# A change to a kernel

A Trainium2 kernel in Tile. Each change is traced through the code before it is run; then its result is given, and at the end why.

## The reference

~~~python
import numpy as np
import jax
import jax.numpy as jnp
def _softmax(x, axis=-1):
    return jax.nn.softmax(x, axis=axis)
def _gelu(x):
    return jax.nn.gelu(x, approximate=True)
def _silu(x):
    return jax.nn.silu(x)
def _sigmoid(x):
    return jax.nn.sigmoid(x)
def _layernorm(x, axis=-1, eps=1e-05):
    m = jnp.mean(x, axis=axis, keepdims=True)
    v = jnp.var(x, axis=axis, keepdims=True)
    return (x - m) / jnp.sqrt(v + eps)
def _scatter_add(tgt, idx, src, axis=0):
    return tgt.at[idx].add(src)
def _segment_sum(src, seg, n):
    return jax.ops.segment_sum(src, seg, n)
kernel_name = 'mk_adaln_d1_jaxref_r8_563a82'
def setup_inputs(seed: int=0):
    np.random.seed(seed)
    _w = jnp.asarray
    def _L0_attn_setup():
        import jax, jax.numpy as jnp
        import numpy as np
        D_HEAD = 64
        MASK_FILL = -1000000.0
        key = jax.random.key(seed)
        ks = jax.random.split(key, 5)
        batch, seq, d_model, n_heads, d_head = (4, 256, 128, 16, D_HEAD)
        bound_qkv = float(np.sqrt(6.0 / (d_model + n_heads * d_head)))
        bound_out = float(np.sqrt(6.0 / (d_head + n_heads * d_model)))
        return {'resid': jax.random.normal(ks[0], (batch, seq, d_model), dtype=jnp.float32), 'W_Q': jax.random.uniform(ks[1], (d_model, n_heads, d_head), jnp.float32, -bound_qkv, bound_qkv), 'W_K': jax.random.uniform(ks[2], (d_model, n_heads, d_head), jnp.float32, -bound_qkv, bound_qkv), 'W_V': jax.random.uniform(ks[3], (d_model, n_heads, d_head), jnp.float32, -bound_qkv, bound_qkv), 'W_out': jax.random.uniform(ks[4], (d_head, n_heads, d_model), jnp.float32, -bound_out, bound_out), 'b_out': jnp.zeros((d_model,), dtype=jnp.float32)}
    _L0_attn_in = _L0_attn_setup()
    def _L0_ffn_setup():
        import jax, jax.numpy as jnp
        import numpy as np
        from jax import lax
        D = 128
        H = 512
        E = 8
        TOPK = 2
        key = jax.random.key(seed)
        ks = jax.random.split(key, 7)
        s = 0.02
        return {'x': jax.random.normal(ks[0], (2, 256, D), dtype=jnp.float32), 'W1': jax.random.normal(ks[1], (E, D, H), dtype=jnp.float32) * s, 'b1': jnp.zeros((E, H), dtype=jnp.float32), 'W2': jax.random.normal(ks[2], (E, H, D), dtype=jnp.float32) * s, 'b2': jnp.zeros((E, D), dtype=jnp.float32), 'Wr': jax.random.normal(ks[3], (D, E), dtype=jnp.float32) * s, 'br': jnp.zeros((E,), dtype=jnp.float32)}
    _L0_ffn_in = _L0_ffn_setup()
    _L0_c = _w((lambda *s: np.random.randn(*s).astype(np.float32) * 0.05)(16, 128))
    _L0_wmod = _w((lambda *s: np.random.randn(*s).astype(np.float32) * 0.05)(128, 6 * 128) * 128 ** (-0.5))
    _d = {'L0_attn_resid': _L0_attn_in['resid'], 'L0_attn_W_Q': _L0_attn_in['W_Q'], 'L0_attn_W_K': _L0_attn_in['W_K'], 'L0_attn_W_V': _L0_attn_in['W_V'], 'L0_attn_W_out': _L0_attn_in['W_out'], 'L0_attn_b_out': _L0_attn_in['b_out'], 'L0_ffn_W1': _L0_ffn_in['W1'], 'L0_ffn_b1': _L0_ffn_in['b1'], 'L0_ffn_W2': _L0_ffn_in['W2'], 'L0_ffn_b2': _L0_ffn_in['b2'], 'L0_ffn_Wr': _L0_ffn_in['Wr'], 'L0_ffn_br': _L0_ffn_in['br'], 'L0_c': _L0_c, 'L0_wmod': _L0_wmod}
    _x0 = _d['L0_attn_resid']
    _d['L0_attn_resid'] = jax.random.normal(jax.random.fold_in(jax.random.key(seed), 1), (16, 512, 128), dtype=_x0.dtype)
    del _x0
    return _d
def reference(L0_attn_resid, L0_attn_W_Q, L0_attn_W_K, L0_attn_W_V, L0_attn_W_out, L0_attn_b_out, L0_ffn_W1, L0_ffn_b1, L0_ffn_W2, L0_ffn_b2, L0_ffn_Wr, L0_ffn_br, L0_c, L0_wmod):
    def _L0_attn_ref(resid, W_Q, W_K, W_V, W_out, b_out):
        import jax, jax.numpy as jnp
        import numpy as np
        D_HEAD = 64
        MASK_FILL = -1000000.0
        seq = resid.shape[1]
        d_head = W_Q.shape[-1]
        q = jnp.einsum('bsd,dhk->bshk', resid, W_Q)
        k = jnp.einsum('bsd,dhk->bshk', resid, W_K)
        v = jnp.einsum('bsd,dhk->bshk', resid, W_V)
        scores = jnp.einsum('bqhk,bkhd->bhqd', q, k.astype(q.dtype)) if False else jnp.einsum('bqhc,bshc->bhqs', q, k)
        scores = scores / jnp.sqrt(jnp.asarray(d_head, dtype=scores.dtype))
        causal_mask = jnp.triu(jnp.ones((seq, seq), dtype=bool), k=1)
        scores = jnp.where(causal_mask, MASK_FILL, scores)
        probs = jax.nn.softmax(scores, axis=-1)
        z = jnp.einsum('bhqs,bshc->bqhc', probs, v)
        out = jnp.einsum('bqhc,chd->bqd', z, W_out) + b_out
        return out
    def _L0_ffn_ref(x, W1, b1, W2, b2, Wr, br):
        import jax, jax.numpy as jnp
        import numpy as np
        from jax import lax
        D = 128
        H = 512
        E = 8
        TOPK = 2
        B, S, _ = x.shape
        xf = x.reshape(-1, D)
        logits = xf @ Wr + br
        topv, _ = lax.top_k(logits, TOPK)
        thresh = topv[:, TOPK - 1:TOPK]
        masked = jnp.where(logits >= thresh, logits, -jnp.inf)
        weights = jax.nn.softmax(masked, axis=-1)
        h = jax.nn.gelu(jnp.einsum('td,edh->eth', xf, W1) + b1[:, None, :], approximate=False)
        expert_out = jnp.einsum('eth,ehd->etd', h, W2) + b2[:, None, :]
        out = jnp.einsum('etd,te->td', expert_out, weights)
        return out.reshape(B, S, D)
    x = L0_attn_resid
    mod = (_silu(L0_c) @ L0_wmod).reshape(L0_c.shape[0], 6, 1, -1)
    sa, ca, ga, sb, cb, gb = (mod[:, 0], mod[:, 1], mod[:, 2], mod[:, 3], mod[:, 4], mod[:, 5])
    ga = (2 * (ga >= 0) - 1) * jnp.maximum(jnp.abs(ga), 0.25)
    gb = (2 * (gb >= 0) - 1) * jnp.maximum(jnp.abs(gb), 0.25)
    h = _layernorm(x, axis=-1) * (1 + ca) + sa
    x = x + ga * _L0_attn_ref(h, L0_attn_W_Q, L0_attn_W_K, L0_attn_W_V, L0_attn_W_out, L0_attn_b_out)
    h = _layernorm(x, axis=-1) * (1 + cb) + sb
    x = x + gb * _L0_ffn_ref(h, L0_ffn_W1, L0_ffn_b1, L0_ffn_W2, L0_ffn_b2, L0_ffn_Wr, L0_ffn_br)
    return x
_drawn_inputs = setup_inputs
def setup_inputs(seed=0):
    import zlib
    import numpy as np
    out = dict(_drawn_inputs(seed))
    spreads = {'L0_attn_b_out': (0.0, 0.338),
     'L0_ffn_b1': (0.0, 0.8),
     'L0_ffn_b2': (0.0, 0.487),
     'L0_ffn_br': (0.0, 0.46)}
    factors = {'L0_attn_W_Q': 8.0,
     'L0_attn_W_K': 8.0,
     'L0_attn_W_V': 4.134,
     'L0_attn_W_out': 4.081,
     'L0_ffn_W1': 5.97,
     'L0_ffn_W2': 5.39,
     'L0_ffn_Wr': 3.655}
    for name, (base, spread) in spreads.items():
        noise = np.random.default_rng([zlib.crc32(name.encode()), seed]).standard_normal(out[name].shape)
        drawn = base * np.exp(spread * noise) if base else spread * noise
        out[name] = jnp.asarray(drawn.astype(out[name].dtype))
    for name, factor in factors.items():
        out[name] = (out[name] * factor).astype(out[name].dtype)
    return out
~~~

## The kernel

This version passes the check below. Parts that the changes do not touch are left out, as marked.

~~~python
from contextlib import ExitStack
import concourse.bass as bass
import concourse.tile as tile
from concourse import mybir
from concourse._compat import with_exitstack
from concourse.bass import ts
from concourse.masks import make_causal_mask, make_identity
FP = mybir.dt.float32
I32 = mybir.dt.int32
AF = mybir.ActivationFunctionType
ALU = mybir.AluOpType
AX = mybir.AxisListType
P = 128
# ... lines 14 to 16 left out
def kernel_body(
# ... lines 18 to 33 left out
    out: bass.AP,
):
    nc = tc.nc
    B, S, D = resid.shape
    NH, DH = w_q.shape[1:]
    E, _, HID = w1.shape
    assert D == P and 2 * DH == P and S == 512 and NH == 16 and E == 8
    NT = S // P
    NP = NH // 2
    VH = 2 if NH * DH > 512 else 1
# ... lines 44 to 56 stand in the diff
    work = ctx.enter_context(tc.tile_pool(name="work", bufs=2))
    small = ctx.enter_context(tc.tile_pool(name="small", bufs=3))
    ring = ctx.enter_context(tc.tile_pool(name="ring", bufs=4, space=bass.MemoryType.PSUM))
    def banks(name):
        return ring.tile([P, 2, 512], FP, tag="ring", name=name)
    def bank(name):
        return banks(name)[:, 0, :]
    rt = ctx.enter_context(tc.tile_pool(name="rt", bufs=1))
    dram = ctx.enter_context(tc.tile_pool(name="dram", bufs=1, space=bass.MemoryType.DRAM))
# ... lines 66 to 68 left out
    class Pinned:
        last, free = None, []
        def behind(self, ins, others):
            for other in others:
                tc.add_manual_dep(
# ... lines 74 to 76 left out
                    reason="program order",
                )
        def call(self, name, free, *args, **kw):
            made = getattr(nc.gpsimd, name)(*args, **kw)
            self.behind(made.ins, [self.last] if self.last else [])
            if free:
                self.free.append(made.ins)
            else:
                self.behind(made.ins, self.free)
                self.last, self.free = made.ins, []
            return made
# ... lines 88 to 98 left out
    wmod_sb = work.tile([P, 6, D], FP, tag="pT", name="wmod_sb")
# ... lines 100 to 127 left out
    nc.scalar.activation(sg, c_sb, AF.Exp, scale=-1.0)
# ... lines 129 to 131 left out
    ps = bank("ps_scT")
# ... lines 133 to 135 left out
    ps = bank("ps_mod")
# ... lines 137 to 141 left out
    ps = bank("ps_gate")
# ... lines 143 to 156 left out
    ps = bank("ps_ss")
# ... lines 158 to 163 left out
        ps = bank(f"ps_{name}_{b}")
# ... lines 165 to 171 left out
    def gate_a(b):
        copy = gate_rows(b, 0, "ga")
        evictions.append(lambda: gates.update({b: copy()}))
    ps = bank("ps_b1")
    nc.tensor.transpose(ps[:, : E * NHC], b1_sb, ident[: E * NHC, : E * NHC])
# ... lines 177 to 186 stand in the diff
        for k in range(NHC):
            nc.sync.dma_start(
                out=wall[:, HID + k * D : HID + (k + 1) * D].rearrange("(e p) d -> e p d", p=P),
                in_=w2[:, k * P : (k + 1) * P, :],
            )
        nc.sync.dma_start(
            out=wall[:, HID + NHC * D : HID + NHC * D + D].rearrange("(e p) d -> e p d", p=P),
            in_=b2.unsqueeze(1).to_broadcast([E, P, D]),
        )
        nc.sync.dma_start(
            out=wall[:, ROWW - NHC :].rearrange("(e p) k -> p e k", p=P),
            in_=b1T.rearrange("p (e k) -> p e k", k=NHC),
# ... lines 199 to 206 stand in the diff
    nc.gpsimd.affine_select(
        out=after, in_=after, pattern=[[-1, P]], base=0, channel_multiplier=1,
        compare_op=ALU.is_ge, fill=1.0,
# ... lines 210 to 225 stand in the diff
        x = x_tiles[b]
        n = f"{b}_{which}"
        st = small.tile([P, NT, nc.vector.BN_STATS_DIM], FP, tag="st", name=f"st_{n}", bufs=2)
        mv = small.tile([P, NT, nc.vector.BN_AGGR_DIM], FP, tag="mv", name=f"mv_{n}", bufs=2)
        for t in range(NT):
            nc.vector.bn_stats(out=st[:, t, :], in_=x[:, t, :])
            nc.vector.bn_aggr(out=mv[:, t, :], in_=st[:, t, :])
        rstd = small.tile([P, NT], FP, tag="rstd", name=f"rstd_{n}", bufs=2)
        nc.vector.tensor_scalar_add(rstd, mv[:, :, 1], EPS)
        xn = work.tile([P, NT, D], FP, tag="xn", name=f"xn_{n}")
        xn_tiles[b, which] = (xn, mv, rstd)
    def deviation(b, which):
        _, _, rstd = xn_tiles[b, which]
# ... lines 239 to 245 left out
    def transposed(b, hT):
        xn, _, _ = xn_tiles.pop((b, 0))
        ps = bank(f"ps_hT_{b}")
# ... lines 249 to 254 left out
    def modulation_rows(b):
        ps = bank(f"ps_row_{b}")
        nc.tensor.matmul(ps[:, : 2 * D], ident[:, b : b + 1].to_broadcast([P, P]), shift_scale, start=True, stop=True)
        row = small.tile([P, 2 * D], FP, tag="row", name=f"row_{b}", bufs=2)
# ... lines 259 to 261 left out
    h2_rows = {b: dram.tile([S, D], FP, name=f"h2_rows_{b}") for b in range(B)}
# ... lines 263 to 265 left out
    def kept(a):
        return a.rearrange("(p t) d -> p t d", p=P)
    offs = {}
    def offset(b):
        _, mv, rstd = xn_tiles[b, 1]
        offs[b] = small.tile([P, NT], FP, tag="off", name=f"off_{b}", bufs=2)
        nc.vector.scalar_tensor_tensor(offs[b], mv[:, :, 0], -1.0, rstd, ALU.mult, ALU.mult)
    def second_norm(b):
        x = x_tiles[b]
        xn, _, rstd = xn_tiles.pop((b, 1))
        row = row_tiles.pop(b)
        off = offs.pop(b)
# ... lines 278 to 281 left out
        full = [P, NT, D]
# ... lines 283 to 287 left out
    hT1 = {}
# ... lines 289 to 294 left out
        ps = banks(f"ps_qk_{b}_{n}")
        nc.tensor.matmul(ps[:, 0, :], wq_sb[:, ts(n, P)], hT1[b], start=True, stop=True)
        nc.tensor.matmul(ps[:, 1, :], wk_sb[:, ts(n, P)], hT1[b], start=True, stop=True)
        qk = work.tile([P, 2, S], FP, tag="qk", name=f"qk_{b}_{n}")
# ... lines 299 to 304 left out
        ps = banks(f"ps_v_{b}_{vh}_{half_of}")
# ... lines 306 to 313 left out
        qk = qk_tiles[b, n]
        ps = banks(f"sc_{b}_{n}_{tiles[0]}")
        width = sum((i + 1) * P for i in tiles)
        p = work.tile([P, 2, width], FP, tag=f"p_{tiles[0]}", name=f"p_{b}_{n}_{tiles[0]}")
        off = 0
# ... lines 319 to 329 left out
        ps, p, r = p_tiles[b, n, i]
# ... lines 331 to 346 left out
        _, p, r = p_tiles[b, n, i]
        nmax, den, _ = stats[b, n, i]
# ... lines 349 to 353 left out
        _, p, r = p_tiles[b, n, i]
        _, den, rden = stats.pop((b, n, i))
# ... lines 356 to 360 left out
            pT_tiles[b, n] = work.tile([P, 2, NT, S], FP, tag="pT", name=f"pT_{b}_{n}")
        pT = pT_tiles[b, n]
        ps = banks(f"ps_pT_{b}_{n}_{tiles[0]}")
        copies = []
        off = 0
# ... lines 366 to 383 left out
        v, pT = v_tiles[b, n // (NP // VH)], pT_tiles.pop((b, n))
        col = n % (NP // VH) * P
        ps = bank(f"ps_z_{b}_{n}")
# ... lines 387 to 398 left out
    def attend(cur, prev, nxt, first=(), middle=(), last=()):
# ... lines 400 to 438 left out
        ps = bank(f"ps_o_{b}_{half_of}")
# ... lines 440 to 452 left out
        ps = attn_out.pop((b, half_of))
# ... lines 454 to 460 left out
    def attended(b):
        x = x_tiles[b]
        ga = gates.pop(b)
        o = attn_sum.pop(b)
        gpsimd.tensor_tensor(o, o, ga.unsqueeze(1).to_broadcast([P, NT, D]), ALU.mult)
        gpsimd.tensor_tensor(x, x, o, ALU.add)
    logit_banks = {}
    def logits(b):
        ps = bank(f"ps_r_{b}")
# ... lines 470 to 494 stand in the diff
        for t in range(NT):
            nc.vector.max(top[:, t, :], lg[:, t, :])
        nc.vector.tensor_tensor(wt, lg, top[:, :, 0:1].to_broadcast(full), ALU.subtract)
        nc.scalar.activation(wt, wt, AF.Exp)
        nc.vector.tensor_tensor(sel, lg, top[:, :, 1:2].to_broadcast(full), ALU.is_ge)
        nc.vector.tensor_mul(wt, wt, sel)
        nc.vector.tensor_reduce(den, wt, AX.X, ALU.add)
        nc.vector.reciprocal(den, den)
        nc.vector.tensor_tensor(wt, wt, den.unsqueeze(2).to_broadcast(full), ALU.mult)
    def first_hT(b):
        hT1[b] = work.tile([P, S], FP, tag="hT1", name=f"hT1_{b}")
# ... lines 506 to 508 left out
        ps = bank(f"ps_hT2_{b}")
# ... lines 510 to 521 left out
    def finishing(b):
        return [
# ... lines 524 to 529 left out
            lambda: layernorm(b, 1),
            lambda: deviation(b, 1),
            lambda: offset(b),
            lambda: second_norm(b),
            lambda: second_hT(b),
# ... lines 535 to 672 stand in the diff
    def weight_block(k):
        blocks[k] = work.tile([P, 3, ROWW], FP, tag="pT", name=f"wexp_{k}")
        for j in range(3):
            if 3 * k + j < len(TILES):
                g, s = TILES[3 * k + j]
                row = nc.values_load(
                    groups[g].rows_of[0:1, s : s + 1],
                    engines=(ET.SP,),
                    min_val=0,
                    max_val=(E - 1) * P,
                    skip_runtime_bounds_check_because="the expert's number is clamped",
                )
                nc.sync.dma_start(out=blocks[k][:, j, :], in_=wall[bass.ds(row, P), :])
    def slot_weights(k):
# ... lines 687 to 716 stand in the diff
            nc.scalar.activation(
                hid[:, j, :], parts[j], AF.Gelu, bias=wts[:, ROWW - NHC + j : ROWW - NHC + j + 1]
            )
        return hid
# ... lines 721 to 729 stand in the diff
                    hid[:, j, ts(c, P)],
                    wts[:, HID + j * D : HID + (j + 1) * D],
                    start=(j == 0),
# ... lines 733 to 748 stand in the diff
                out=ys[g],
                out_offset=bass.IndirectOffsetOnAxis(ap=to_rows[k][:, c : c + 1], axis=0),
                in_=y_blocks[k // YB][:, k % YB, c, :],
                in_offset=None,
# ... lines 753 to 760 stand in the diff
        hid = {}
        for k in range(n + 1):
            if k % 2 == 0 and k + 6 < n:
                slot_load(k + 6)
            if k < n:
                hid[k] = slot_hidden(k, hT.pop(k))
            if k + 1 < n:
                hT[k + 1] = slot_rows(k + 1)
            if k > 1:
                slot_send(k - 2)
            if k > 0:
                slot_out(k - 1, hid.pop(k - 1))
            if k % 3 == 0 and 0 < k and k + 3 < n:
                weight_block(k // 3 + 1)
# ... lines 775 to 804 stand in the diff
        e = 3 * len(dense_blocks)
        m = min(3, E - e)
        if m <= 0:
            return
        wts = work.tile([P, 3, ROWW], FP, tag="pT", name=f"dense_w_{e}_{len(blocks)}")
        for j in range(m):
            nc.sync.dma_start(out=wts[:, j, :], in_=wall[(e + j) * P : (e + j + 1) * P, :])
        dense_blocks.append(wts)
    def dense_hidden(e, wts, hT):
        halves = []
        for k in range(0, NHC, 2):
            hid = work.tile([P, 2, S], FP, tag=("qk", "p_3")[k // 2], name=f"dense_hid_{e}_{k}")
# ... lines 817 to 820 left out
            for j in range(2):
                at = ROWW - NHC + k + j
# ... lines 823 to 825 left out
        ps = bank(f"ps_de_{e}")
# ... lines 827 to 847 left out
    def dense(b, hT, x, wt):
        gb = gate_rows(b, 1, "gb")()
        y = work.tile([P, NT, D], FP, tag="o", name=f"dense_y_{b}", bufs=1)
        nc.vector.memset(y, 0.0)
        hid = {}
        while len(dense_blocks) < 2:
            dense_block()
        for e in range(E + 1):
            if e < E:
                hid[e] = dense_hidden(e, dense_blocks[e // 3][:, e % 3, :], hT)
            if e > 0:
                dense_out(e - 1, dense_blocks[(e - 1) // 3][:, (e - 1) % 3, :], hid.pop(e - 1), wt, y)
            if e and e % 3 == 0:
                dense_block()
            yield
        dense_blocks.clear()
        nc.vector.tensor_tensor(y, y, gb.unsqueeze(1).to_broadcast([P, NT, D]), ALU.mult)
        nc.vector.tensor_tensor(y, y, x, ALU.add)
        nc.sync.dma_start(out=in_rows(out[b]), in_=y)
    def dense_rest(b):
        h = work.tile([P, NT, D], FP, tag="hT1", name=f"rest_h_{b}")
        nc.sync.dma_start(out=h, in_=kept(h2_rows[b]))
        x = work.tile([P, NT, D], FP, tag="x", name=f"rest_x_{b}", bufs=3)
        nc.sync.dma_start(out=x, in_=in_rows(out[b]))
        hT = work.tile([P, S], FP, tag="hT2", name=f"rest_hT_{b}", bufs=1)
        ps = bank(f"ps_rest_{b}")
# ... lines 874 to 883 stand in the diff
                return
    for part in starting(0):
# ... lines 886 to 892 stand in the diff
        nxt = pairs[at + 1] if at + 1 < len(pairs) else None
        first, middle, last = [], [], []
        if n == 0 and b + 1 < B and b + 1 not in x_tiles:
            load_x(b + 1)
        if (b, n) == (0, 2):
            lay_out()
        if b + 1 < B:
            ln, dev, norm, hT, v0, v1 = starting(b + 1)
            middle += {2: [ln]}.get(n, [])
            last += {2: [dev], 4: [norm]}.get(n, [])
            first += {5: [hT], 6: [v0], 7: [v1]}.get(n, [])
        if n in (0, 4):
            first.append(lambda b=b, n=n: project_v(b, 1, n // 4))
        if b:
            ga, o0, o1, add0, add1, row, ln, dev, off, norm, hT, lg, wt = finishing(b - 1)
# ... lines 908 to 970 stand in the diff
    some = const.tile([P, 1], I32, name="some")
    nc.vector.tensor_copy(some, ps[:, 0:1])
    with tc.If(nc.values_load(some[0:1, 0:1], min_val=0, max_val=P) > 0):
        for b in range(B):
            dense_rest(b)
# ... lines 976 to 991 left out
_OUTS = [((16, 512, 128), "float32")]
def kernel(**inputs):
# ... lines 994 to 1000 left out
    for name in _INS:
        a = _np.ascontiguousarray(inputs[name])
        arrays[f"in_{name}_dram"] = a
        args.append(nc.dram_tensor(f"in_{name}_dram", a.shape, _mybir.dt.from_np(a.dtype), kind="ExternalInput").ap())
    for i, (shape, dtype) in enumerate(_OUTS):
        dt = _mybir.dt.from_np(_np.dtype(dtype))
        args.append(nc.dram_tensor(f"out_{i}_dram", shape, dt, kind="ExternalOutput").ap())
# ... lines 1008 to 1010 left out
    got = tuple(r.results[0][f"out_{i}_dram"] for i in range(len(_OUTS)))
    return got[0]
~~~

## The check

Each version is built for the chip and then run in the instruction-level simulator with its race detector on. The run must end, and the outputs must be finite and agree with the reference within bounds. A version can fail by a data race, a semaphore race, a deadlock, NaN or inf, wrong values, a read of memory that it has not written, or a refusal by the build. The simulator fills memory that was never written with NaN and refuses most reads of bytes that still belong to an earlier tile. Tile gives a tile its slot at its first write; tiles of one tag take their slots in the order in which the code first writes them, while other ready work may be reordered; a deadlock over slots is found when the kernel is built.

## Change 1, to the kernel above

~~~diff
--- before.py
+++ after.py
@@ -44,13 +44,15 @@
     VW = NH * DH // VH
     NHC = HID // P
     LAST = B - 1
-    GROUPS = [list(range(0, 11)), list(range(11, B))]
+    GROUPS = [list(range(0, B - 2)), [B - 2, B - 1]]
     GROUP_OF = {b: g for g, members in enumerate(GROUPS) for b in members}
-    TT = 256
-    C = TT // P
+    TT = [256, 128]
+    C = [n // P for n in TT]
     NO_ROW = 1 << 24
-    GT = [len(members) * NT for members in GROUPS]
-    NST = [2 * n * P // TT + E - 1 for n in GT]
+    def tiles_after(g, elements):
+        return 2 * elements * S // TT[g] + E - 1
+    NST = [tiles_after(g, len(members)) for g, members in enumerate(GROUPS)]
+    FRESH = [S // n for n in TT]
     ROWW = HID + NHC * D + D + NHC
     QSCALE = 1.0 / float(DH) ** 0.5
     const = ctx.enter_context(tc.tile_pool(name="const", bufs=1))
@@ -177,10 +179,10 @@
     b1T = const.tile([P, E * NHC], FP, name="b1T")
     nc.vector.tensor_copy(b1T, ps[:, : E * NHC])
     wall = dram.tile([E * P, ROWW], FP, name="wall")
-    empty = const.tile([P, C, D + 1], FP, name="empty")
+    empty = const.tile([P, max(C), D + 1], FP, name="empty")
     nc.gpsimd.memset(empty, 0.0)
     nc.gpsimd.memset(empty.bitcast(I32)[:, :, D : D + 1], NO_ROW)
-    hs = [dram.tile([NST[g] * TT, D + 1], FP, name=f"hs_{g}") for g in range(len(GROUPS))]
+    hs = [dram.tile([NST[g] * TT[g], D + 1], FP, name=f"hs_{g}") for g in range(len(GROUPS))]
     ys = [dram.tile([2 * len(members) * S, D], FP, name=f"ys_{g}") for g, members in enumerate(GROUPS)]
     def lay_out():
         nc.sync.dma_start(out=wall[:, :HID], in_=w1.rearrange("e d h -> (e d) h"))
@@ -199,8 +201,11 @@
         )
         for g in range(len(GROUPS)):
             nc.sync.dma_start(
-                out=hs[g].rearrange("(s p c) d -> p s (c d)", p=P, c=C),
-                in_=empty.rearrange("p c d -> p (c d)").unsqueeze(1).to_broadcast([P, NST[g], C * (D + 1)]),
+                out=hs[g].rearrange("(s p c) d -> p s (c d)", p=P, c=C[g]),
+                in_=empty[:, : C[g], :]
+                .rearrange("p c d -> p (c d)")
+                .unsqueeze(1)
+                .to_broadcast([P, NST[g], C[g] * (D + 1)]),
             )
     after = const.tile([P, P], FP, name="after")
     nc.gpsimd.memset(after, 0.0)
@@ -210,16 +215,16 @@
     )
     ones = const.tile([P, P], FP, name="ones")
     nc.gpsimd.memset(ones, 1.0)
-    full_tiles = [n * P // TT for n in GT]
-    tile_rows = const.tile([P, max(full_tiles)], FP, name="tile_rows")
-    nc.gpsimd.iota(tile_rows, pattern=[[TT, max(full_tiles)]], base=0, channel_multiplier=0,
-                   allow_small_or_imprecise_dtypes=True)
-    slot_no = const.tile([P, max(NST)], FP, name="slot_no")
-    nc.gpsimd.iota(slot_no, pattern=[[1, max(NST)]], base=0, channel_multiplier=0,
-                   allow_small_or_imprecise_dtypes=True)
-    part_no = const.tile([P, 1], FP, name="part_no")
-    nc.gpsimd.iota(part_no, pattern=[[0, 1]], base=0, channel_multiplier=1,
-                   allow_small_or_imprecise_dtypes=True)
+    tile_rows = [const.tile([P, NST[g]], FP, name=f"tile_rows_{g}") for g in range(len(GROUPS))]
+    for g in range(len(GROUPS)):
+        nc.gpsimd.iota(tile_rows[g], pattern=[[TT[g], NST[g]]], base=0, channel_multiplier=0,
+                       allow_small_or_imprecise_dtypes=True)
+    over_e = const.tile([P, NT, E], FP, name="over_e")
+    nc.gpsimd.memset(over_e, 1.0)
+    nc.gpsimd.memset(over_e[:, :, 0:1], 0.0)
+    over_t = const.tile([P, E, NT + 1], FP, name="over_t")
+    nc.gpsimd.memset(over_t, 1.0)
+    nc.gpsimd.memset(over_t[:, :, 0:1], 0.0)
     xn_tiles = {}
     evictions = []
     def layernorm(b, which):
@@ -470,25 +475,16 @@
         for t in range(NT):
             nc.tensor.matmul(ps[:, ts(t, E)], hT2[b][:, ts(t, P)], wr_sb, start=True, stop=True)
         logit_banks[b] = ps
-    most = const.tile([P, 1], FP, name="most")
-    nc.vector.memset(most, 0.0)
-    class Group:
-        def __init__(self, g, tiles):
-            self.wt = rt.tile([P, tiles, E], FP, tag="wt", name=f"wt_{g}")
-            self.sel = rt.tile([P, tiles, E], FP, tag="sel", name=f"sel_{g}")
-            self.more = rt.tile([P, tiles, E], FP, tag=f"more_{g}", name=f"more_{g}")
-    groups = {}
+    more = const.tile([P, B * NT, E], FP, name="more")
+    weight = const.tile([P, 2, B * NT], FP, name="weight")
+    chosen_by = {}
     def weights(b):
         ps = logit_banks.pop(b)
         lg = small.tile([P, NT, E], FP, tag="lg", name=f"lg_{b}", bufs=2)
         top = small.tile([P, NT, 8], FP, tag="top", name=f"top_{b}", bufs=2)
         den = small.tile([P, NT], FP, tag="rd", name=f"rd_{b}", bufs=2)
-        g = GROUP_OF[b]
-        if g not in groups:
-            groups[g] = Group(g, GT[g])
-        at = b - GROUPS[g][0]
-        at = slice(at * NT, (at + 1) * NT)
-        wt, sel = groups[g].wt[:, at, :], groups[g].sel[:, at, :]
+        wt, sel = (small.tile([P, NT, E], FP, tag=what, name=f"{what}_{b}", bufs=2) for what in ("wt", "sel"))
+        chosen_by[b] = wt, sel
         full = [P, NT, E]
         ps3 = ps[:, : NT * E].rearrange("p (t e) -> p t e", e=E)
         nc.vector.tensor_tensor(lg, ps3, br_sb.unsqueeze(1).to_broadcast(full), ALU.add)
@@ -535,138 +531,152 @@
             lambda: logits(b),
             lambda: weights(b),
         ]
-    def route(g):
-        G, gt, nst = groups[g], GT[g], NST[g]
-        wt, sel = G.wt, G.sel
-        full = [P, gt, E]
-        def tmp(name):
-            return rt.tile([P, gt, E], FP, tag=name, name=f"{name}_{g}")
-        nth, nth2 = tmp("nth"), tmp("nth2")
-        src, dst = sel, nth
-        for step in (1, 2, 4):
-            nc.vector.tensor_copy(dst[:, :, :step], src[:, :, :step])
-            nc.vector.tensor_tensor(dst[:, :, step:], src[:, :, step:], src[:, :, : E - step], ALU.add)
-            src, dst = dst, (nth2 if dst is nth else nth)
-        nth = src
+    class Group:
+        def __init__(self, g):
+            def state(name, shape):
+                t = rt.tile(shape, FP, tag=f"{name}_{g}", name=f"{name}_{g}")
+                nc.vector.memset(t, 0.0)
+                return t
+            self.counts = state("counts", [P, E, NT + 1])
+            self.held = state("held", [P, E])
+            self.shift = state("shift", [P, E])
+            self.fresh = state("fresh", [P, E + 1])
+            self.expert = state("expert", [P, NST[g]])
+    groups = {}
+    slots_of = {}
+    def route(b):
+        g = GROUP_OF[b]
+        at = slice(b * NT, (b + 1) * NT)
+        full, both = [P, NT, E], [P, 2, NT, E]
+        def tmp(name, shape, dtype=FP, bufs=1):
+            return rt.tile(shape, dtype, tag=name, name=f"{name}_{b}", bufs=bufs)
+        kept_tiles = {}
+        def choose():
+            if g not in groups:
+                groups[g] = Group(g)
+            wt, sel = chosen_by[b]
+            nth = tmp("nth", full)
+            flat = "p t e -> p (t e)"
+            nc.vector.tensor_tensor_scan(
+                nth.rearrange(flat), over_e.rearrange(flat), sel.rearrange(flat), 0.0, ALU.mult, ALU.add
+            )
+            chosen = kept_tiles["chosen"] = tmp("chosen", both, bufs=2)
+            for r in range(2):
+                nc.vector.scalar_tensor_tensor(chosen[:, r], nth, 1.0 + r, sel, ALU.is_equal, ALU.mult)
+            nc.vector.scalar_tensor_tensor(more[:, at, :], nth, 2.0, wt, ALU.is_gt, ALU.mult)
+            two = kept_tiles["two"] = tmp("two", full)
+            nc.vector.tensor_tensor(two, chosen[:, 0], chosen[:, 1], ALU.add)
+        def count():
+            ps = kept_tiles["ps"] = bank(f"ps_count_{b}")
+            flat = kept_tiles["two"].rearrange("p t e -> p (t e)")
+            for k, m in enumerate((after, ones)):
+                nc.tensor.matmul(ps[:, k * NT * E : (k + 1) * NT * E], m, flat, start=True, stop=True)
+        def rank():
+            G = groups[g]
+            before, whole = (
+                kept_tiles["ps"][:, k * NT * E : (k + 1) * NT * E].rearrange("p (t e) -> p t e", e=E)
+                for k in range(2)
+            )
+            nc.vector.tensor_copy(G.counts[:, :, 1:], whole.rearrange("p t e -> p e t"))
+            upto = kept_tiles["upto"] = tmp("upto", [P, E, NT + 1])
+            flat = "p e t -> p (e t)"
+            nc.vector.tensor_tensor_scan(
+                upto.rearrange(flat), over_t.rearrange(flat), G.counts.rearrange(flat), 0.0, ALU.mult, ALU.add
+            )
+            pos = kept_tiles["pos"] = tmp("pos", full)
+            nc.vector.tensor_tensor(pos, before, upto[:, :, :NT].rearrange("p e t -> p t e"), ALU.add)
+        def extend():
+            G = groups[g]
+            now = kept_tiles["upto"][:, :, NT]
+            lack = tmp("lack", [P, E])
+            nc.vector.tensor_tensor(lack, now, G.held, ALU.subtract)
+            need = tmp(f"need_{g}", [P, E, FRESH[g]])
+            wide = [P, E, FRESH[g]]
+            nc.vector.tensor_tensor(
+                need,
+                lack.unsqueeze(2).to_broadcast(wide),
+                tile_rows[g][:, : FRESH[g]].unsqueeze(1).to_broadcast(wide),
+                ALU.is_gt,
+            )
+            new = G.fresh[:, 1:]
+            nc.vector.tensor_reduce(new, need, AX.X, ALU.add)
+            nc.vector.tensor_scalar_mul(new, new, float(TT[g]))
+            ends = kept_tiles["ends"] = tmp("ends", [P, E + 1])
+            nc.vector.tensor_tensor_scan(ends, ones[:, : E + 1], G.fresh, 0.0, ALU.mult, ALU.add)
+            to_new = kept_tiles["to_new"] = tmp("to_new", [P, E])
+            nc.vector.tensor_tensor(to_new, ends[:, :E], G.held, ALU.subtract)
+            back = kept_tiles["back"] = tmp("back", [P, E])
+            nc.vector.tensor_tensor(back, G.shift, to_new, ALU.subtract)
+        def place():
+            G = groups[g]
+            pos = kept_tiles["pos"]
+            room = tmp("room", full)
+            nc.vector.tensor_tensor(room, pos, G.held.unsqueeze(1).to_broadcast(full), ALU.is_lt)
+            nc.vector.tensor_tensor(room, room, kept_tiles["back"].unsqueeze(1).to_broadcast(full), ALU.mult)
+            nc.vector.tensor_tensor(pos, pos, kept_tiles["to_new"].unsqueeze(1).to_broadcast(full), ALU.add)
+            nc.vector.tensor_tensor(pos, pos, room, ALU.add)
+        def pick():
+            wt, _ = chosen_by.pop(b)
+            chosen = kept_tiles["chosen"]
+            part = tmp("part", both)
+            nc.vector.tensor_tensor(part, chosen, kept_tiles["pos"].unsqueeze(1).to_broadcast(both), ALU.mult)
+            where = tmp("where", [P, 2, NT])
+            nc.vector.tensor_reduce(where, part, AX.X, ALU.add)
+            slots_of[b] = tmp("slot", [P, 2, NT], I32, bufs=2)
+            nc.vector.tensor_copy(slots_of[b], where)
+            nc.vector.tensor_tensor(part, chosen, wt.unsqueeze(1).to_broadcast(both), ALU.mult)
+            nc.vector.tensor_reduce(weight[:, :, at], part, AX.X, ALU.add)
+        def carry_on():
+            G = groups[g]
+            ends, new = kept_tiles["ends"], G.fresh[:, 1:]
+            past = tmp(f"past_{g}", [P, NST[g], E])
+            wide = [P, NST[g], E]
+            nc.vector.tensor_tensor(
+                past,
+                tile_rows[g].unsqueeze(2).to_broadcast(wide),
+                ends[:, 1:].unsqueeze(1).to_broadcast(wide),
+                ALU.is_ge,
+            )
+            add = tmp(f"add_{g}", [P, NST[g]])
+            nc.vector.tensor_reduce(add, past[:, :, : E - 1], AX.X, ALU.add)
+            nc.vector.tensor_tensor(G.expert, G.expert, add, ALU.add)
+            nc.vector.scalar_tensor_tensor(
+                G.expert, past[:, :, E - 1], 1.0 - E, G.expert, ALU.mult, ALU.add
+            )
+            moved = tmp("moved", [P, E])
+            nc.vector.scalar_tensor_tensor(moved, new, 0.0, kept_tiles["back"], ALU.is_gt, ALU.mult)
+            nc.vector.tensor_tensor(G.shift, G.shift, moved, ALU.subtract)
+            nc.vector.tensor_tensor(G.held, G.held, new, ALU.add)
+            nc.vector.tensor_copy(G.counts[:, :, 0:1], kept_tiles["upto"][:, :, NT:])
+            nc.vector.tensor_copy(G.fresh[:, 0:1], ends[:, E:])
+            if b == GROUPS[g][-1]:
+                G.rows_of = rt.tile([P, NST[g]], I32, tag=f"rows_of_{g}", name=f"rows_of_{g}")
+                nc.vector.tensor_scalar_mul(G.rows_of, G.expert, float(P))
+        return [choose, count, rank, extend, place, pick, carry_on]
+    def scattering(b):
+        g = GROUP_OF[b]
+        rows = [work.tile([P, NT, D + 1], FP, tag="rows", name=f"rows_{b}_{r}") for r in range(2)]
+        for r in range(2):
+            nc.sync.dma_start(out=rows[r][:, :, :D], in_=kept(h2_rows[b]))
         yield
-        first, second = tmp("first"), tmp("second")
-        nc.vector.scalar_tensor_tensor(first, nth, 1.0, sel, ALU.is_equal, ALU.mult)
-        nc.vector.scalar_tensor_tensor(second, nth, 2.0, sel, ALU.is_equal, ALU.mult)
-        nc.vector.scalar_tensor_tensor(G.more, nth, 2.0, wt, ALU.is_gt, ALU.mult)
-        any_more = rt.tile([P, 1], FP, tag="any_more", name=f"any_more_{g}")
-        nc.vector.tensor_reduce(any_more, G.more.rearrange("p t e -> p (t e)"), AX.X, ALU.max)
-        nc.vector.tensor_max(most, most, any_more)
-        yield
-        two, pos = nth, dst
-        nc.vector.tensor_tensor(two, first, second, ALU.add)
-        flat = two.rearrange("p t e -> p (t e)")
-        yield
-        ps = banks(f"ps_count_{g}")
-        ps_before, ps_all = ps[:, 0, :], ps[:, 1, :]
-        nc.tensor.matmul(ps_before[:, : gt * E], after, flat, start=True, stop=True)
-        nc.tensor.matmul(ps_all[:, : gt * E], ones, flat, start=True, stop=True)
-        carry = rt.tile([P, E, gt], FP, tag="carry", name=f"carry_{g}")
-        nc.vector.memset(carry, 1.0)
-        nc.vector.memset(carry[:, :, 0:1], 0.0)
-        carry = carry.rearrange("p e t -> p (e t)")
-        tot = rt.tile([P, E, gt], FP, tag="tot", name=f"tot_{g}")
-        nc.vector.tensor_copy(tot, ps_all[:, : gt * E].rearrange("p (t e) -> p e t", e=E))
-        yield
-        upto = rt.tile([P, E, gt], FP, tag="upto", name=f"upto_{g}")
-        nc.vector.tensor_tensor_scan(
-            upto.rearrange("p e t -> p (e t)"),
-            carry,
-            tot.rearrange("p e t -> p (e t)"),
-            0.0,
-            ALU.mult,
-            ALU.add,
-        )
-        yield
-        need = rt.tile([P, E, full_tiles[g]], FP, tag="need", name=f"need_{g}")
-        wide = [P, E, full_tiles[g]]
-        nc.vector.tensor_tensor(
-            need,
-            upto[:, :, gt - 1 : gt].to_broadcast(wide),
-            tile_rows[:, : full_tiles[g]].unsqueeze(1).to_broadcast(wide),
-            ALU.is_gt,
-        )
-        tiles_of = rt.tile([P, E], FP, tag="tiles_of", name=f"tiles_of_{g}")
-        nc.vector.tensor_reduce(tiles_of, need, AX.X, ALU.add)
-        end = rt.tile([P, E], FP, tag="end", name=f"end_{g}")
-        nc.vector.tensor_tensor_scan(end, ones[:, :E], tiles_of, 0.0, ALU.mult, ALU.add)
-        yield
-        past = rt.tile([P, nst, E], FP, tag="past", name=f"past_{g}")
-        wide = [P, nst, E]
-        nc.vector.tensor_tensor(
-            past,
-            slot_no[:, :nst].unsqueeze(2).to_broadcast(wide),
-            end.unsqueeze(1).to_broadcast(wide),
-            ALU.is_ge,
-        )
-        expert = rt.tile([P, nst], FP, tag="expert", name=f"expert_{g}")
-        nc.vector.tensor_reduce(expert, past, AX.X, ALU.add)
-        yield
-        nc.vector.tensor_scalar(expert, expert, float(E - 1), float(P), ALU.min, ALU.mult)
-        G.rows_of = rt.tile([P, nst], I32, tag=f"rows_of_{g}", name=f"rows_of_{g}")
-        nc.vector.tensor_tensor(G.rows_of, expert, part_no.to_broadcast([P, nst]), ALU.add)
-        yield
-        start = rt.tile([P, E], FP, tag="start", name=f"start_{g}")
-        nc.vector.tensor_tensor(start, end, tiles_of, ALU.subtract)
-        nc.vector.tensor_scalar_mul(start, start, float(TT))
-        nc.vector.tensor_tensor(upto, upto, tot, ALU.subtract)
-        nc.vector.tensor_tensor(upto, upto, start.unsqueeze(2).to_broadcast([P, E, gt]), ALU.add)
-        yield
-        nc.vector.tensor_tensor(
-            pos,
-            ps_before[:, : gt * E].rearrange("p (t e) -> p t e", e=E),
-            upto.rearrange("p e t -> p t e"),
-            ALU.add,
-        )
-        G.slot = rt.tile([P, 2, gt], I32, tag="slot", name=f"slot_{g}", bufs=2)
-        G.weight = rt.tile([P, 2, gt], FP, tag="weight", name=f"weight_{g}", bufs=2)
-        slot = rt.tile([P, 2, gt], FP, tag="slotf", name=f"slotf_{g}")
-        for r, chosen in enumerate((first, second)):
-            nc.vector.tensor_tensor(two, pos, chosen, ALU.mult)
-            nc.vector.tensor_reduce(slot[:, r, :], two, AX.X, ALU.add)
-            nc.vector.tensor_tensor(two, wt, chosen, ALU.mult)
-            nc.vector.tensor_reduce(G.weight[:, r, :], two, AX.X, ALU.add)
-            yield
-        nc.vector.tensor_copy(G.slot, slot)
-        G.routed = True
-    def scattering(g):
-        G = groups[g]
-        rows = {}
-        todo = [(b, r) for b in GROUPS[g] for r in range(2)]
-        def load(b, r):
-            rows[b, r] = work.tile([P, NT, D + 1], FP, tag="rows", name=f"rows_{b}_{r}")
-            nc.sync.dma_start(out=rows[b, r][:, :, :D], in_=kept(h2_rows[b]))
-        def number(b, r):
+        for r in range(2):
             gpsimd.iota(
-                rows[b, r].bitcast(I32)[:, :, D],
+                rows[r].bitcast(I32)[:, :, D],
                 pattern=[[1, NT]],
                 base=((b - GROUPS[g][0]) * 2 + r) * S,
                 channel_multiplier=NT,
             )
-        def send(b, r, t):
-            i = (b - GROUPS[g][0]) * NT + t
-            ins = gpsimd.call(
-                "indirect_dma_start",
-                True,
-                out=hs[g],
-                out_offset=bass.IndirectOffsetOnAxis(ap=G.slot[:, r, i : i + 1], axis=0),
-                in_=rows[b, r][:, t, :],
-                in_offset=None,
-            )
-            tc.declare_no_dep(ins.ins, group=f"scatter_{g}", reason="rows of their own")
-            tc.add_to_no_dep_group(f"scatter_{g}", ins.ins)
-        load(*todo[0])
-        for k, (b, r) in enumerate(todo):
             for t in range(NT):
-                if t == 0:
-                    number(b, r)
-                if t == 2 and k + 1 < len(todo):
-                    load(*todo[k + 1])
-                send(b, r, t)
+                ins = gpsimd.call(
+                    "indirect_dma_start",
+                    True,
+                    out=hs[g],
+                    out_offset=bass.IndirectOffsetOnAxis(ap=slots_of[b][:, r, t : t + 1], axis=0),
+                    in_=rows[r][:, t, :],
+                    in_offset=None,
+                )
+                tc.declare_no_dep(ins.ins, group=f"scatter_{g}", reason="rows of their own")
+                tc.add_to_no_dep_group(f"scatter_{g}", ins.ins)
                 yield
     TILES = [(g, s) for g in range(len(GROUPS)) for s in range(NST[g])]
     blocks = {}
@@ -687,30 +697,32 @@
         return blocks[k // 3][:, k % 3, :]
     row_blocks = {}
     def slot_load(k):
-        row_blocks[k] = work.tile([P, 2, C, D + 1], FP, tag=("p_2", "p_1")[k // 2 % 2], name=f"hrow_{k}")
+        row_blocks[k] = work.tile([P, 2, max(C), D + 1], FP, tag=("p_2", "p_1")[k // 2 % 2], name=f"hrow_{k}")
         for j in range(2):
             if k + j < len(TILES):
                 g, s = TILES[k + j]
                 nc.sync.dma_start(
-                    out=row_blocks[k][:, j],
-                    in_=hs[g][s * TT : (s + 1) * TT, :].rearrange("(p c) d -> p c d", c=C),
+                    out=row_blocks[k][:, j, : C[g]],
+                    in_=hs[g][s * TT[g] : (s + 1) * TT[g], :].rearrange("(p c) d -> p c d", c=C[g]),
                 )
     to_rows = {}
     def slot_rows(k):
+        g, _ = TILES[k]
         h = row_blocks[k // 2 * 2][:, k % 2]
         ps = bank(f"ps_hs_{k}")
-        for c in range(C):
+        for c in range(C[g]):
             nc.tensor.transpose(ps[:, ts(c, P)], h[:, c, :D], ident)
-        hT = work.tile([P, TT], FP, tag="hT1", name=f"hsT_{k}")
-        nc.vector.tensor_copy(hT, ps[:, :TT])
-        to_rows[k] = small.tile([P, C], I32, tag="to_rows", name=f"to_rows_{k}", bufs=6)
-        nc.vector.tensor_copy(to_rows[k], h.bitcast(I32)[:, :, D])
+        hT = work.tile([P, TT[g]], FP, tag="hT1", name=f"hsT_{k}")
+        nc.vector.tensor_copy(hT, ps[:, : TT[g]])
+        to_rows[k] = small.tile([P, C[g]], I32, tag="to_rows", name=f"to_rows_{k}", bufs=16)
+        nc.vector.tensor_copy(to_rows[k], h.bitcast(I32)[:, : C[g], D])
         return hT
     def slot_hidden(k, hT):
+        n = TT[TILES[k][0]]
         wts = slot_weights(k)
-        hid = work.tile([P, NHC, TT], FP, tag="p_3", name=f"hid_{k}")
+        hid = work.tile([P, NHC, n], FP, tag="p_3", name=f"hid_{k}")
         ps = banks(f"ps_h_{k}")
-        parts = [ps[:, j // 2, j % 2 * TT : (j % 2 + 1) * TT] for j in range(NHC)]
+        parts = [ps[:, j // 2, j % 2 * n : (j % 2 + 1) * n] for j in range(NHC)]
         for j in range(NHC):
             nc.tensor.matmul(parts[j], wts[:, ts(j, P)], hT, start=True, stop=True)
         for j in range(NHC):
@@ -721,9 +733,10 @@
     y_blocks = {}
     YB = 4
     def slot_out(k, hid):
+        n = C[TILES[k][0]]
         wts = slot_weights(k)
         ps = bank(f"ps_e_{k}")
-        for c in range(C):
+        for c in range(n):
             for j in range(NHC):
                 nc.tensor.matmul(
                     ps[:, ts(c, D)],
@@ -733,16 +746,19 @@
                     stop=(j == NHC - 1),
                 )
         if k % YB == 0:
-            y_blocks[k // YB] = work.tile([P, YB, C, D], FP, tag="qk", name=f"yrow_{k // YB}")
+            y_blocks[k // YB] = work.tile([P, YB, max(C), D], FP, tag="qk", name=f"yrow_{k // YB}")
         nc.vector.tensor_tensor(
-            y_blocks[k // YB][:, k % YB],
-            ps[:, : C * D].rearrange("p (c d) -> p c d", d=D),
-            wts[:, HID + NHC * D : HID + NHC * D + D].unsqueeze(1).to_broadcast([P, C, D]),
+            y_blocks[k // YB][:, k % YB, :n],
+            ps[:, : n * D].rearrange("p (c d) -> p c d", d=D),
+            wts[:, HID + NHC * D : HID + NHC * D + D].unsqueeze(1).to_broadcast([P, n, D]),
             ALU.add,
         )
+    sent = {}
+    fetched_by = []
     def slot_send(k):
         g, _ = TILES[k]
-        for c in range(C):
+        sent[k] = []
+        for c in range(C[g]):
             ins = gpsimd.call(
                 "indirect_dma_start",
                 True,
@@ -753,8 +769,11 @@
                 bounds_check=2 * len(GROUPS[g]) * S - 1,
                 oob_is_err=False,
             )
+            sent[k].append(ins.ins)
             tc.declare_no_dep(ins.ins, group=f"result_{g}", reason="rows of their own")
             tc.add_to_no_dep_group(f"result_{g}", ins.ins)
+            for fetch_ins in fetched_by:
+                tc.declare_no_dep(ins.ins, fetch_ins, reason="rows of elements that are complete")
     def slots():
         n = len(TILES)
         hT = {0: slot_rows(0)}
@@ -775,30 +794,34 @@
             yield k
         slot_send(n - 1)
     got_tiles = {}
-    def fetch(b, tag):
+    def fetch(b):
         g = GROUP_OF[b]
         i = b - GROUPS[g][0]
         x = work.tile([P, NT, D], FP, tag="zT", name=f"x2_{b}", bufs=NP + 2)
         nc.sync.dma_start(out=x, in_=kept(x_rows[b]))
-        got = work.tile([P, 2, NT, D], FP, tag=tag, name=f"got_{b}")
-        nc.sync.dma_start(
-            out=got, in_=ys[g][2 * i * S : 2 * (i + 1) * S, :].rearrange("(r p t) d -> p r t d", r=2, p=P)
-        )
+        got = work.tile([P, 2, NT, D], FP, tag="v", name=f"got_{b}")
+        rows = ys[g][2 * i * S : 2 * (i + 1) * S, :].rearrange("(r p t) d -> p r t d", r=2, p=P)
+        if g == 0:
+            ins = gpsimd.dma_start(out=got, in_=rows).ins
+            for k in range(tiles_after(0, i + 1), len(TILES)):
+                for late in sent.get(k, ()):
+                    tc.declare_no_dep(ins, late, reason="rows of elements that are not complete")
+            fetched_by.append(ins)
+        else:
+            nc.sync.dma_start(out=got, in_=rows)
         got_tiles[b] = x, got
-    def combine(b, adder):
+    def combine(b):
         x, got = got_tiles.pop(b)
-        g = GROUP_OF[b]
-        G = groups[g]
         gb = gate_rows(b, 1, "gb")()
         y = work.tile([P, NT, D], FP, tag="zT", name=f"y_{b}", bufs=NP + 2)
         for t in range(NT):
-            i = (b - GROUPS[g][0]) * NT + t
-            nc.scalar.activation(y[:, t, :], got[:, 0, t, :], AF.Identity, scale=G.weight[:, 0, i : i + 1])
+            i = b * NT + t
+            nc.scalar.activation(y[:, t, :], got[:, 0, t, :], AF.Identity, scale=weight[:, 0, i : i + 1])
             nc.vector.scalar_tensor_tensor(
-                y[:, t, :], got[:, 1, t, :], G.weight[:, 1, i : i + 1], y[:, t, :], ALU.mult, ALU.add
+                y[:, t, :], got[:, 1, t, :], weight[:, 1, i : i + 1], y[:, t, :], ALU.mult, ALU.add
             )
         nc.vector.tensor_tensor(y, y, gb.unsqueeze(1).to_broadcast([P, NT, D]), ALU.mult)
-        adder.tensor_tensor(y, y, x, ALU.add)
+        (gpsimd if b == LAST - 1 else nc.vector).tensor_tensor(y, y, x, ALU.add)
         nc.sync.dma_start(out=in_rows(out[b]), in_=y)
     dense_blocks = []
     def dense_block():
@@ -874,10 +897,10 @@
         for t in range(NT):
             nc.tensor.transpose(ps[:, ts(t, P)], h[:, t, :], ident)
         nc.scalar.copy(hT, ps)
-        g = GROUP_OF[b]
-        at = (b - GROUPS[g][0]) * NT
-        for _ in dense(b, hT, x, groups[g].more[:, at : at + NT, :]):
+        for _ in dense(b, hT, x, more[:, b * NT : (b + 1) * NT, :]):
             pass
+    routes = {}
+    scatters = []
     def take(tasks, n):
         for _ in range(n):
             if next(tasks, tasks) is tasks:
@@ -886,7 +909,6 @@
         part()
     project_qk(0, 0)
     evict()
-    routing = scattered = iter(())
     pairs = [(b, n) for b in range(B) for n in range(NP)]
     for at, (b, n) in enumerate(pairs):
         prev = pairs[at - 1] if at else None
@@ -908,63 +930,62 @@
             first += {0: [ga], 1: [o0], 2: [o1], 3: [row], 5: [hT], 6: [lg]}.get(n, [])
             middle += {3: [ln], 4: [off]}.get(n, [])
             last += {1: [add0], 2: [add1], 3: [dev], 4: [norm], 6: [wt]}.get(n, [])
-            for g, members in enumerate(GROUPS):
-                if b - 1 == members[-1] and n == 7:
-                    routing = route(g)
-                    if g == 0:
-                        scattered = scattering(g)
-        middle.append(lambda: take(routing, 1))
-        last.append(lambda: take(routing, 1))
-        if 0 in groups and hasattr(groups[0], "routed") and n not in (2, 4):
-            last.append(lambda n=n: take(scattered, 3 if n == 3 else 5))
+        if n == 7 and b:
+            routes[b - 1] = route(b - 1)
+            last.append(routes[b - 1].pop(0))
+        if b > 1:
+            parts = routes[b - 2]
+            if n == 0:
+                first.append(parts.pop(0))
+            if n in (0, 1, 2, 3, 5):
+                last.append(parts.pop(0))
+            if n == 3:
+                last.append(lambda b=b: scatters.append(scattering(b - 2)) or next(scatters[-1]))
+            if n > 4:
+                last.append(lambda: take(scatters[-1], 3))
         if at == len(pairs) - 1:
-            take(scattered, 1000)
-            slot_load(0)
-            slot_load(2)
+            first.append(lambda: take(scatters[-1], 10))
         attend((b, n), prev, nxt, first, middle, last)
     weight_block(0)
+    slot_load(0)
+    slot_load(2)
     attend(None, pairs[-1], None)
     slot_load(4)
     ends = finishing(LAST)
     for _ in range(5):
         ends.pop(0)()
         evict()
-    ends.insert(5, lambda: None)
-    scattered = None
-    ready = list(GROUPS[0])
-    fetched = []
+    row, ln, dev, off, norm, hT, lg, wt = ends
+    steps = {0: [row, ln], 1: [dev], 2: [off, norm], 4: [hT], 5: [lg], 6: [wt]}
+    for k, part in enumerate(routes[LAST - 1]):
+        steps.setdefault(max(k - 1, 0), []).append(part)
+    routes[LAST] = route(LAST)
+    for k, part in enumerate(routes[LAST]):
+        steps.setdefault(7 + k, []).append(part)
     for at in slots():
         evict()
         if at == 0:
             weight_block(1)
-        if ends:
-            ends.pop(0)()
-            if at == 0 or at == 2:
-                ends.pop(0)()
-            if not ends:
-                routing = route(1)
-        else:
-            take(routing, 2)
-        if hasattr(groups[1], "routed") and at < NST[0]:
-            if scattered is None:
-                scattered = scattering(1)
-            take(scattered, 2)
-        if at == NST[0] - 8:
-            take(scattered, 1000)
-        if at >= NST[0] + 4 and at % 2 == 0:
-            if len(fetched) > 1:
-                combine(fetched.pop(0), nc.vector)
-            if ready:
-                fetched.append(ready.pop(0))
-                fetch(fetched[-1], "v")
-    for b in fetched:
-        combine(b, nc.vector)
-    for k, b in enumerate(GROUPS[1]):
-        fetch(b, ("v", "pT")[k % 2])
-        if k:
-            combine(GROUPS[1][k - 1], gpsimd)
-    combine(LAST, gpsimd)
+        for part in steps.pop(at, ()):
+            part()
+        if at in (6, 14):
+            scatters.append(scattering(LAST - 1 if at == 6 else LAST))
+            next(scatters[-1])
+        if at > 6 and at not in (14, 15):
+            take(scatters[-1], 1)
+        b, part = divmod(at - tiles_after(0, 1) - 4, S * 2 // TT[0])
+        if 0 <= b < len(GROUPS[0]):
+            if part == 0:
+                fetch(b)
+            if part == 3:
+                combine(b)
+    for b in GROUPS[1]:
+        fetch(b)
+    for b in GROUPS[1]:
+        combine(b)
     in_order.__exit__(None, None, None)
+    most = small.tile([P, 1], FP, tag="rd", name="most", bufs=2)
+    nc.vector.tensor_reduce(most, more.rearrange("p t e -> p (t e)"), AX.X, ALU.max)
     nc.vector.tensor_scalar(most, most, 0.0, None, ALU.is_gt)
     ps = bank("ps_most")
     nc.tensor.matmul(ps[:, 0:1], ones, most, start=True, stop=True)
~~~

### Trace

1. The diff, in order.
   - Constants: GROUPS becomes 14 + 2 elements; TT = [256, 128]; C = [2, 1]; NST = `tiles_after`; FRESH = [2, 4].
   - `hs` and the fill in `lay_out` are sized per group, `empty` by `max(C)`.
   - `tile_rows` is per group, `over_e` and `over_t` are new, and `slot_no` and `part_no` go.
   - `more` and `weight` become const tiles; `wt` and `sel` are small tiles per element.
   - `route(b)` works per element, with carried state in `Group`.
   - `scattering(b)` works per element: tag "rows", 2 loads, 8 indirect sends into `hs[g]`.
   - The `slot_*` functions take sizes per group; `to_rows` gets bufs=16; `sent` and `fetched_by` lift dependencies.
   - `fetch` uses a gpsimd DMA for group 0; `combine` reads the const `weight`.
   - The main loop and the slot loop get new schedules; `most` moves to the end in tag "rd".

2. Sizes. NST[0] = 2·14·512/256 + 7 = 63. NST[1] = 2·2·512/128 + 7 = 23. TILES holds 86. Summed over 8 experts, ceil(n_e/TT) is at most total/TT + 7, so allocation fits. `empty[:, :1, :]` for group 1 is 129 words, matching C·(D+1). The fill covers both tensors.

3. Does the running rank place rows correctly? `over_t` is 0 at the head of each expert, so `upto[e,0]` is the carried count and `upto[e,t]` is that count plus the first t column blocks. `pos = before + upto[:, :, :NT]` is an exclusive rank. One element adds at most 512 rows to an expert, so `lack` needs at most 2 tiles of 256 or 4 of 128, which is FRESH. `ends[:E]` is where an expert's new tiles start. A rank below `held` gets pos + to_new + shift − to_new = pos + shift, the old tile; the others get pos − held + start. `moved` sets `shift` to `to_new` only where `new > 0`. This closes.

4. Is the expert of each tile right? A tile in expert e's new range passes e of the first seven ends. A tile past all ends gets 7 − 7 = 0, and an older tile gets 0. `rows_of = expert·128` lacks the partition number, but `values_load` reads partition 0 only, where that number was 0. The largest value is 896, inside `max_val`.

5. Are the new operands legal? `rank` reads one PSUM input (`before`) and one SBUF input (`upto`). The count matmuls write 32 columns each at 0 and 32 of one bank, each start and stop, so nothing accumulates across them. No gpsimd operation gets a PSUM operand.

6. Main-loop routing. `routes[b-1]` is built at n=7 and `choose` is popped. Six parts remain: `count` and `rank` at n=0, then `extend` 1, `place` 2, `pick` 3, `carry_on` 5. `scattering(b-2)` starts at n=3 after `pick`, so `slots_of` exists. `take(..., 3)` at n=5, 6, 7 offers 9 steps for 8 sends. For b=15 the final `first` entry takes 10, so element 13 is complete before the slots. `carry_on` of element 13 at b=15, n=5 sets `rows_of` before `weight_block(0)`.

7. Slot-loop routing. For element 14, `count` and `rank` run at 0, `extend` at 1, `place` at 2, `pick` at 3, `carry_on` at 4. For element 15, `weights` is at 6 and the seven parts at 7 to 13; `pick` is at 12. Scatters begin at 6 and 14, after both picks. The first group 1 rows are loaded by `slot_load(62)` at k=56, after the scatters. Order closes.

8. Does every scatter in the slot loop get sent? The generator's first `next` issues two loads and stops at the first `yield`. Each later `next` issues one indirect DMA and stops at the `yield` inside `for t`. Two r times four t is 8 sends.
   - `slots()` yields once per k. At at=6 `scatters.append(scattering(LAST - 1))` and one `next` run; `at > 6` is false.
   - Takes of 1 come at 7, 8, 9, 10, 11, 12, 13: seven.
   - At at=14 `scatters[-1]` becomes element 15's generator, and 14 and 15 are excluded. From 16 on, takes serve element 15, whose 8 sends end at 23.

   The sends of element 14 are (0,0) to (0,3), (1,0), (1,1), (1,2). The eighth, r=1 t=3, is never issued. No later line takes from the older generator.

9. Consequences. The `hs_1` rows counted for those 128 tokens keep the fill: data 0 and NO_ROW = 1<<24 in column D. `slot_send` skips them, since `bounds_check` is 2·2·512 − 1 = 2047 and `oob_is_err=False`. In `ys_1`, `base` for r=1 is 512, so the rows 512 + 4p + 3 for p = 0..127 get no writer. No fill of `ys` is printed. `fetch(14)` reads `ys[1][0:1024]`, including them, into `got[:, 1, 3, :]`, and `combine(14)` multiplies that by `weight[:, 1, 59]`. Never-written memory is NaN, so the rows of `ys_1` without a writer are NaN when `fetch(14)` reads them.

10. Fetches of group 0. `fetch(b)` is at at = 15+4b and `slot_send(at-2)` has run up to tile 13+4b. The needed tiles are 0 to 10+4b. Lifted dependencies start at tile 11+4b, which cannot hold rows of elements up to b. `combine(13)` is at 70, below 86. Later sends freed from `fetched_by` carry rows of other elements.

11. Slots. Tag "v" has two buffers and the last two fetches use two. "zT" has ten buffers for x, x, y, y. "rows" is written twice per element, and the unfinished generator has no traced instruction left to wait on. `to_rows` is read two trips after its write, with 16 buffers. No cycle shows.

12. Forecast. The riskiest ordering, the lifted `ys_0` dependencies, closes by the tile count. The certain fault is the seventh-of-eight scatter for element 14: 128 rows of `ys_1` are read unwritten on every schedule. It should surface as NaN on the way to the output; a report of the unwritten read itself is the alternative.

Verdict before the run: it produces NaN or inf (chance of passing: 4 in 100).

### Result

The version produced NaN or inf.

~~~text
NonfiniteError: ys_1_158 has 16384 nan elements, 12.5%
~~~

## Trying a fix

Steps 8 and 9 found it: element 14's eighth send is never issued. The 16384 NaN elements are its 128 rows of 128, 12.5% of the 1024 rows that `fetch(14)` reads from `ys_1`. The loop must supply eight takes before trip 14; starting one trip earlier does.

~~~diff
--- before.py
+++ after.py
@@ -969,8 +969,8 @@
         for part in steps.pop(at, ()):
             part()
-        if at in (6, 14):
-            scatters.append(scattering(LAST - 1 if at == 6 else LAST))
+        if at in (5, 14):
+            scatters.append(scattering(LAST - 1 if at == 5 else LAST))
             next(scatters[-1])
-        if at > 6 and at not in (14, 15):
+        if at > 5 and at not in (14, 15):
             take(scatters[-1], 1)
         b, part = divmod(at - tiles_after(0, 1) - 4, S * 2 // TT[0])
~~~

Takes now come at trips 6 to 13, eight for eight sends, before element 15 takes over both "rows" buffers at 14. The start at 5 still follows element 14's `pick` at 3, so `slots_of[14]` exists. Element 15 keeps its takes from 16 to 23. Every row of `ys_1` then has a writer. The remaining risk is a fault that the NaN hid, such as a race over the lifted `ys_0` dependencies, which the tile count argues against. Chance of passing: 87 in 100.

The patched version passed the check.

The run confirms the cause and the shifted start; the patched version was not run on a chip. The patch cures the fault and gives up one trip between `pick` and element 14's loads. The earlier start alone would not do, as `at > 6` would still give seven takes; `at > 5` alone, with the start kept at 6, would give eight, at trips 6 to 13, because `take` stands after the start in the same trip (not run). "must supply eight takes before trip 14" is too strong: the bound is the replacement of `scatters[-1]`, which could instead move to trip 15, with takes at 7 to 14. The pass does not prove the lifted `ys_0` dependencies for other inputs.

## Why change 1 failed

The rule, from `scattering` and `take`: each generator needs one `next` for its loads and eight for its sends before it is replaced, because later takes reach only `scatters[-1]`. Before the change, `take(scattered, 1000)` drained whatever the schedule had left.

A chip is harmed too (not run): `combine` would use whatever DRAM held, a quarter of element 14's tokens losing their second expert's result.

The trace in hindsight. The forecast was right, by the right cause; steps 8 and 9 decided it. Two phrases are false. In step 12, "the seventh-of-eight scatter for element 14": the missing send is the eighth, as step 8 itself says. In step 11, "`to_rows` is read two trips after its write": trip k writes tile k + 1 in `slot_rows(k + 1)` and reads tile k - 2 in `slot_send(k - 2)`, so the read comes three trips after the write, which 16 buffers still cover. The result settles step 12's alternative: the report is NaN found in `ys_1`. The reasoning of step 10 on lifted dependencies and of step 11 on slots concerns lines that the patched version keeps, and it passed.

To carry over. When a generator that issues DMAs is advanced from a hand-written schedule and then replaced as the last of a list, count its `next` calls up to the replacement against its yields, excluded trips included.
